# A change to a kernel

A Trainium2 kernel in Tile for eight cores. Each change is traced through the code before it is run; then its result is given, and at the end why.

## The inputs

From the reference program:

~~~python
kernel_name = 'mk_seq_preln_d1_jaxref_r4_e393f2'
~~~

The reference program's inputs, by name, type and shape, before any split over the cores:

~~~text
L0_attn_x: bfloat16 [32, 512, 256]
L0_attn_W_dq: bfloat16 [64, 256]
L0_attn_W_uq: bfloat16 [256, 64]
L0_attn_W_dkv: bfloat16 [64, 256]
L0_attn_W_uk: bfloat16 [256, 64]
L0_attn_W_uv: bfloat16 [256, 64]
L0_attn_W_o: bfloat16 [256, 256]
L0_ffn_weight: bfloat16 [256, 256]
L0_ffn_aux_weight1: bfloat16 [256, 256]
L0_ffn_aux_weight2: bfloat16 [256, 256]
L0_ffn_bias: bfloat16 [256]
~~~

## The kernel

This version passes the check below. Lines that stand in the diff are not repeated here, as marked.

~~~python
# ... lines 1 to 3 stand in the diff
AF = mybir.ActivationFunctionType
AX = mybir.AxisListType
F16, F32, BF16 = dt.float16, dt.float32, dt.bfloat16
NB, T, C, NH, HD, KVL = 4, 512, 256, 16, 16, 64
NEG = -60000.0
# ... lines 9 to 292 stand in the diff
~~~

## The check

Each version is built for the chip and then run in the instruction-level simulator with its race detector on. The run must end, and the outputs must be finite and agree with the reference within bounds. A version can fail by a data race, a semaphore race, a deadlock, NaN or inf, wrong values, a read of memory that it has not written, or a refusal by the build. The simulator fills memory that was never written with NaN and refuses most reads of bytes that still belong to an earlier tile. Tile gives a tile its slot at its first write; tiles of one tag take their slots in the order in which the code first writes them, while other ready work may be reordered; a deadlock over slots is found when the kernel is built. The race detector takes semaphore waits and drains, with what follows from them, as order. Queue order serves between TensorE's matmuls and transposes, except in the row-tile case below; on another engine it does not order a compute instruction's write after an earlier compute instruction's read, whatever the distance. It also counts as data races, when nothing orders them, two engines on one PSUM bank and 32-partition quadrant, reads included; two matmuls from different row tiles of one tiling mode into one bank and quadrant; and two Pool instructions in which different Q7 cores both read or both write the same 16 partitions, the cores being counted from each operand's start partition. A wait on an engine's compute instruction covers its earlier compute instructions. Most reads of SBUF or PSUM bytes last written under another tensor's name are refused, padding included.

## Change 1, to the kernel above

~~~diff
--- before.py
+++ after.py
@@ -1,3 +1,5 @@
+from collections import defaultdict
+from contextlib import ExitStack
 from concourse import mybir
 dt = mybir.dt
 ALU = mybir.AluOpType
@@ -9,284 +11,419 @@
 EPS = 1e-5
 def input_shard_spec():
     return {"L0_attn_x": (("core_a", "core_b", "hbm"), None, None)}
+LAG = 10
+NG = 6
+NQ = 4 * NB
 def kernel(tc, ins, outs):
+    with ExitStack() as es:
+        body(tc, ins, outs, es)
+def body(tc, ins, outs, es):
     nc = tc.nc
     out = outs[0]
     x = ins["L0_attn_x"]
-    with (
-        tc.sbuf_pool(name="cst", bufs=1) as cst,
-        tc.sbuf_pool(name="per", bufs=1) as per,
-        tc.sbuf_pool(name="wk", bufs=2) as wk,
-        tc.sbuf_pool(name="pt", bufs=3) as ptp,
-        tc.psum_pool(name="pmisc", bufs=2) as pmisc,
-        tc.psum_pool(name="psc", bufs=2) as psc,
-        tc.psum_pool(name="pst", bufs=2) as pst,
-    ):
-        xs = per.tile([128, NB, 4, C], BF16, name="xs")
-        for b in range(NB):
-            nc.sync.dma_start(out=xs[:, b], in_=x[b].rearrange("(j p) c -> p j c", p=128))
-        def load2(name, ap):
-            n, m = ap.shape
-            t = cst.tile([128, n // 128, m], BF16, name=name)
-            nc.scalar.dma_start(out=t[:], in_=ap.rearrange("(k p) m -> p k m", p=128))
-            return t
-        wdq = cst.tile([64, C], BF16, name="wdq")
-        nc.scalar.dma_start(out=wdq[:], in_=ins["L0_attn_W_dq"][:, :])
-        wuq = load2("wuq", ins["L0_attn_W_uq"])
-        wuk = load2("wuk", ins["L0_attn_W_uk"])
-        wdkv = cst.tile([64, C], BF16, name="wdkv")
-        nc.scalar.dma_start(out=wdkv[:], in_=ins["L0_attn_W_dkv"][:, :])
-        wuv = load2("wuv", ins["L0_attn_W_uv"])
-        wo = load2("wo", ins["L0_attn_W_o"])
-        w1 = load2("w1", ins["L0_ffn_weight"])
-        w2 = load2("w2", ins["L0_ffn_aux_weight1"])
-        w3 = load2("w3", ins["L0_ffn_aux_weight2"])
-        biast = cst.tile([128, C], BF16, name="biast")
-        nc.vector.memset(biast[:], 0.0)
-        nc.scalar.dma_start(out=biast[0:1, :], in_=ins["L0_ffn_bias"].rearrange("(o c) -> o c", o=1))
-        onesf = cst.tile([128, 512], F16, name="onesf")
-        nc.gpsimd.memset(onesf[:], 1.0)
-        ident = cst.tile([128, 128], F16, name="ident")
-        nc.gpsimd.affine_select(out=ident[:], in_=onesf[:, 0:128], pattern=[[1, 128]], base=0,
-                                channel_multiplier=-1, compare_op=ALU.is_equal, fill=0.0)
-        identb = cst.tile([128, 128], BF16, name="identb")
-        nc.vector.tensor_copy(out=identb[:], in_=ident[:])
-        bsel = cst.tile([128, 128], BF16, name="bsel")
-        nc.vector.memset(bsel[:], 0.0)
-        nc.vector.memset(bsel[0:1, :], 1.0)
-        zer = cst.tile([128, 512], F16, name="zer")
-        nc.vector.memset(zer[:], 0.0)
-        sel = cst.tile([128, 4, 128], F16, name="sel")
-        mskc = cst.tile([128, 4, 128], F16, name="mskc")
+    ET = mybir.EngineType
+    cst = es.enter_context(tc.sbuf_pool(name="cst", bufs=1))
+    per = es.enter_context(tc.sbuf_pool(name="per", bufs=1))
+    wk = es.enter_context(tc.sbuf_pool(name="wk", bufs=2))
+    ptp = es.enter_context(tc.sbuf_pool(name="pt", bufs=8))
+    psc = es.enter_context(tc.psum_pool(name="psc", bufs=2))
+    pst = es.enter_context(tc.psum_pool(name="pst", bufs=4))
+    es.enter_context(tc.manual_schedule(engines={ET.PE, ET.Activation, ET.DVE, ET.Pool, ET.SP}))
+    def pm(shape, dtype, name):
+        return pst.tile(shape, dtype, name=name, tag="b")
+    xs = per.tile([128, NB, 4, C], BF16, name="xs")
+    def load_x(b):
+        nc.sync.dma_start(out=xs[:, b], in_=x[b].rearrange("(j p) c -> p j c", p=128))
+    def load2(name, key):
+        ap = ins[key]
+        n, m = ap.shape
+        t = cst.tile([128, n // 128, m], BF16, name=name)
+        nc.sync.dma_start(out=t[:], in_=ap.rearrange("(k p) m -> p k m", p=128))
+        return t
+    wuq = load2("wuq", "L0_attn_W_uq")
+    wdq = cst.tile([64, C], BF16, name="wdq")
+    nc.sync.dma_start(out=wdq[:], in_=ins["L0_attn_W_dq"][:, :])
+    load_x(0)
+    wuk = load2("wuk", "L0_attn_W_uk")
+    wdkv = cst.tile([64, C], BF16, name="wdkv")
+    nc.sync.dma_start(out=wdkv[:], in_=ins["L0_attn_W_dkv"][:, :])
+    warm = cst.tile([128, 1], F32, name="warm")
+    nc.vector.memset(warm[:], 0.0)
+    nc.scalar.activation(out=warm[:], in_=warm[:], func=AF.Exp)
+    onesb = cst.tile([128, 128], BF16, name="onesb")
+    nc.vector.memset(onesb[:], 1.0)
+    onesf = cst.tile([128, 512], F16, name="onesf")
+    nc.vector.memset(onesf[:], 1.0)
+    negf = cst.tile([32, 512], F16, name="negf")
+    nc.vector.memset(negf[:], NEG)
+    zer = cst.tile([128, 32], F16, name="zer")
+    nc.vector.memset(zer[:], 0.0)
+    mhalf = cst.tile([128, 4], F32, name="mhalf")
+    nc.vector.memset(mhalf[:], -0.5)
+    bsel = cst.tile([128, 128], BF16, name="bsel")
+    nc.vector.memset(bsel[:], 0.0)
+    nc.vector.memset(bsel[0:1, :], 1.0)
+    biast = cst.tile([128, C], BF16, name="biast")
+    nc.vector.memset(biast[:], 0.0)
+    def select(out, in_, pattern, base, cm, op, fill):
+        nc.gpsimd.affine_select(out=out, in_=in_, pattern=pattern, base=base, channel_multiplier=cm,
+                                compare_op=op, fill=fill)
+    identb = cst.tile([128, 128], BF16, name="identb")
+    select(identb[:], onesb[:], [[1, 128]], 0, -1, ALU.is_equal, 0.0)
+    ident = cst.tile([128, 128], F16, name="ident")
+    select(ident[:], onesf[:, 0:128], [[1, 128]], 0, -1, ALU.is_equal, 0.0)
+    cq = cst.tile([32, 512], F16, name="cq")
+    ck = cst.tile([32, 512], F16, name="ck")
+    qPs = [per.tile([128, 4, T], F16, name=f"qP{u}") for u in range(2)]
+    kPs = [per.tile([128, 4, T], F16, name=f"kP{u}") for u in range(2)]
+    def code_rows(u):
+        for dst, src in ((qPs[u], cq), (kPs[u], ck)):
+            for r in range(4):
+                nc.sync.dma_start(out=dst[32 * r + 16:32 * r + 32],
+                                  in_=src[16:32, None, :].broadcast_to([16, 4, T]))
+    select(cq[:], onesf[0:32], [[1, 512]], 512, -32, ALU.is_ge, 0.0)
+    select(cq[:], cq[:], [[-1, 512]], -481, 32, ALU.is_ge, 0.0)
+    select(ck[:], negf[:], [[1, 512]], 480, -32, ALU.is_ge, 0.0)
+    select(ck[:], ck[:], [[0, 512]], -31, 1, ALU.not_equal, 1.0)
+    code_rows(0)
+    sel = cst.tile([128, 4, 128], F16, name="sel")
+    tri = cst.tile([128, 32], F16, name="tri")
+    triT = cst.tile([128, 32], F16, name="triT")
+    def fine_codes():
         for r in range(4):
             rs = slice(32 * r, 32 * r + 32)
-            nc.gpsimd.affine_select(out=sel[rs], in_=onesf[rs].rearrange("p (i t) -> p i t", i=4),
-                                    pattern=[[-32, 4], [1, 128]], base=0, channel_multiplier=-1,
-                                    compare_op=ALU.is_equal, fill=0.0)
-            nc.gpsimd.affine_select(out=mskc[rs], in_=zer[rs].rearrange("p (i t) -> p i t", i=4),
-                                    pattern=[[32, 4], [-1, 128]], base=0, channel_multiplier=1,
-                                    compare_op=ALU.is_ge, fill=NEG)
-        mskt = cst.tile([128, 4, 128], F16, name="mskt")
+            select(sel[rs], onesf[rs].rearrange("p (i t) -> p i t", i=4), [[-32, 4], [1, 128]], 0, -1,
+                   ALU.is_equal, 0.0)
+            select(tri[rs], zer[rs], [[-1, 32]], 0, 1, ALU.is_ge, NEG)
+    def fine_codes_t():
         for r in range(4):
             rs = slice(32 * r, 32 * r + 32)
-            nc.gpsimd.affine_select(out=mskt[rs], in_=zer[rs].rearrange("p (i t) -> p i t", i=4),
-                                    pattern=[[-32, 4], [1, 128]], base=0, channel_multiplier=-1,
-                                    compare_op=ALU.is_ge, fill=NEG)
-        onesrow = cst.tile([128, 1], F32, name="onesrow")
-        nc.vector.memset(onesrow[:], 0.0)
-        onec = cst.tile([128, 1], F32, name="onec")
-        nc.vector.memset(onec[:], 1.0)
-        for r in range(4):
-            rs = slice(32 * r, 32 * r + 32)
-            nc.gpsimd.affine_select(out=onesrow[rs], in_=onec[rs], pattern=[[1, 1]], base=16,
-                                    channel_multiplier=-1, compare_op=ALU.is_equal, fill=0.0)
-        mhalf = cst.tile([128, 4], F32, name="mhalf")
-        nc.vector.memset(mhalf[:], -0.5)
-        def pm(shape, dtype, name):
-            return pmisc.tile(shape, dtype, name=name, tag="m")
-        def transp(src, kin, name):
-            n = src.shape[2] // 128
-            t = cst.tile([128, n, kin * 128], BF16, name=name)
-            for a in range(n):
-                p = pm([128, kin, 128], BF16, "tp")
-                for k in range(kin):
-                    nc.tensor.transpose(p[:, k], src[:, k, a * 128:(a + 1) * 128], identb[:])
-                nc.vector.tensor_copy(out=t[:, a], in_=p[:].rearrange("p k m -> p (k m)"))
-            return t
-        wuqT = cst.tile([64, C], BF16, name="wuqT")
-        p = pm([64, 2, 128], BF16, "tp")
-        for k in range(2):
-            nc.tensor.transpose(p[:, k], wuq[:, k], identb[:])
-        nc.vector.tensor_copy(out=wuqT[:], in_=p[:].rearrange("p k m -> p (k m)"))
-        WQ = cst.tile([128, 2, NH, 32], F16, name="WQ")
-        WK = cst.tile([128, 2, NH, 32], F16, name="WK")
-        WV = cst.tile([128, 2, C], F16, name="WV")
-        nc.vector.memset(WQ[:], 0.0)
-        nc.vector.memset(WK[:], 0.0)
+            select(triT[rs], zer[rs], [[1, 32]], 0, -1, ALU.is_ge, NEG)
+    wuqT = cst.tile([64, C], BF16, name="wuqT")
+    WQ = cst.tile([128, 2, C], F16, name="WQ")
+    WK = cst.tile([128, 2, C], F16, name="WK")
+    WV = cst.tile([128, 2, C], F16, name="WV")
+    WF = cst.tile([128, 2, C], F16, name="WF")
+    AqT = cst.tile([128, 2, C], F16, name="AqT")
+    keffT = cst.tile([64, C], F16, name="keffT")
+    veff = cst.tile([64, C], F16, name="veff")
+    def transp2(src, dst):
+        p = pm([128, 2, 2, 128], BF16, "tp")
+        for a in range(2):
+            for k in range(2):
+                nc.tensor.transpose(p[:, a, k], src[:, k, a * 128:(a + 1) * 128], identb[:])
+        nc.scalar.copy(out=dst[:], in_=p[:].rearrange("p a k m -> p a (k m)"))
+    def two_halves(dst, lhs, rhs):
         p = pm([128, 2, C], F32, "wp")
         for k in range(2):
-            nc.tensor.matmul(p[:, k], lhsT=wdq[:, k * 128:(k + 1) * 128], rhs=wuqT[:], start=True, stop=True)
-        nc.vector.tensor_scalar(out=WQ[:, :, :, 0:16], in0=p[:].rearrange("p k (h d) -> p k h d", h=NH),
-                                scalar1=0.25, scalar2=None, op0=ALU.mult)
-        AqT = cst.tile([128, 2, C], F16, name="AqT")
-        p = pm([128, 2, C], F32, "wp")
-        for k in range(2):
-            nc.tensor.matmul(p[:, k], lhsT=wuqT[:, k * 128:(k + 1) * 128], rhs=wdq[:], start=True, stop=True)
-        nc.vector.tensor_copy(out=AqT[:], in_=p[:])
+            nc.tensor.matmul(p[:, k], lhsT=lhs[:, k * 128:(k + 1) * 128], rhs=rhs[:], start=True, stop=True)
+        return p
+    def contract(lhs, rhs):
         p = pm([64, C], F32, "wp")
         for k in range(2):
-            nc.tensor.matmul(p[:], lhsT=wuk[:, k], rhs=AqT[:, k], start=(k == 0), stop=(k == 1))
-        keffT = cst.tile([64, C], F16, name="keffT")
-        nc.vector.tensor_copy(out=keffT[:], in_=p[:])
+            nc.tensor.matmul(p[:], lhsT=lhs[:, k], rhs=rhs[:, k], start=(k == 0), stop=(k == 1))
+        return p
+    def full(lhs, rhs):
         p = pm([128, 2, C], F32, "wp")
+        for m in range(2):
+            for k in range(2):
+                nc.tensor.matmul(p[:, m], lhsT=lhs[:, k, m * 128:(m + 1) * 128], rhs=rhs[:, k],
+                                 start=(k == 0), stop=(k == 1))
+        return p
+    def ln_stats(src, j, mv, nm):
+        st = wk.tile([128, 6], F32, name="st" + nm)
+        nc.vector.bn_stats(out=st[:], in_=src[:, j])
+        nc.vector.bn_aggr(out=mv[:, j], in_=st[:])
+    def ln_rstd(mv, nm, js=slice(0, 4)):
+        rs = wk.tile([128, 4], F32, name="rs" + nm)
+        nc.gpsimd.tensor_scalar(out=rs[:, js], in0=mv[:, js, 1], scalar1=EPS, scalar2=None, op0=ALU.add)
+        nc.gpsimd.tensor_tensor(out=rs[:, js], in0=rs[:, js], in1=mhalf[:, js], op=ALU.pow)
+        return rs
+    def ln_apply(eng, xn, src, j, mv, rs):
+        eng.tensor_scalar(out=xn[:, j], in0=src[:, j], scalar1=mv[:, j, 0:1],
+                          scalar2=rs[:, j:j + 1], op0=ALU.subtract, op1=ALU.mult)
+    def ln_transpose(xn, xnT, copy):
+        pT = pm([128, 2, T], F16, "xT")
+        for j in range(4):
+            for k in range(2):
+                nc.tensor.transpose(pT[:, k, j * 128:(j + 1) * 128], xn[:, j, k * 128:(k + 1) * 128], ident[:])
+        copy(out=xnT[:], in_=pT[:])
+    state = {}
+    def a_alloc(b):
+        state[b] = dict(
+            qP=qPs[b % 2], kP=kPs[b % 2],
+            mv=wk.tile([128, 4, 2], F32, name="mv1"),
+            xn=wk.tile([128, 4, C], F16, name="xn1"),
+            xnT=wk.tile([128, 2, T], F16, name="xnT1"),
+            u={"q": wk.tile([128, 2, T], F16, name="qU"), "k": wk.tile([128, 2, T], F16, name="kU")},
+            V=wk.tile([128, 4, NH, 17], F16, name="V", bufs=3),
+            x2=wk.tile([128, 4, C], F32, name="x2", bufs=3),
+        )
+        nc.gpsimd.memset(state[b]["V"][:, :, :, 16:17], 1.0)
+        return state[b]
+    def a_proj(b, which, a, copy):
+        s = state[b]
+        u = s["u"][which]
+        dst = s["qP"] if which == "q" else s["kP"]
+        W = WQ if which == "q" else WK
+        p = pm([128, T], F32, "pj")
         for k in range(2):
-            nc.tensor.matmul(p[:, k], lhsT=wdkv[:, k * 128:(k + 1) * 128], rhs=keffT[:], start=True, stop=True)
-        nc.vector.tensor_copy(out=WK[:, :, :, 0:16], in_=p[:].rearrange("p k (h d) -> p k h d", h=NH))
-        woT = transp(wo, 2, "woT")
-        p = pm([64, C], F32, "wp")
-        for k in range(2):
-            nc.tensor.matmul(p[:], lhsT=wuv[:, k], rhs=woT[:, k], start=(k == 0), stop=(k == 1))
-        veff = cst.tile([64, C], F16, name="veff")
-        nc.vector.tensor_copy(out=veff[:], in_=p[:])
-        p = pm([128, 2, C], F32, "wp")
-        for k in range(2):
-            nc.tensor.matmul(p[:, k], lhsT=wdkv[:, k * 128:(k + 1) * 128], rhs=veff[:], start=True, stop=True)
-        nc.vector.tensor_copy(out=WV[:], in_=p[:])
-        def fold_ffn():
-            w1T = transp(w1, 2, "w1T")
-            W12T = cst.tile([128, 2, C], F16, name="W12T")
-            p = pm([128, 2, C], F32, "wp")
-            for m in range(2):
-                for k in range(2):
-                    nc.tensor.matmul(p[:, m], lhsT=w2[:, k, m * 128:(m + 1) * 128], rhs=w1T[:, k],
-                                     start=(k == 0), stop=(k == 1))
-            nc.vector.tensor_copy(out=W12T[:], in_=p[:])
-            WF = cst.tile([128, 2, C], F16, name="WF")
-            p = pm([128, 2, C], F32, "wp")
-            for m in range(2):
-                for k in range(2):
-                    nc.tensor.matmul(p[:, m], lhsT=W12T[:, k, m * 128:(m + 1) * 128], rhs=w3[:, k],
-                                     start=(k == 0), stop=(k == 1))
-            nc.vector.tensor_copy(out=WF[:], in_=p[:])
-            return WF
-        def layernorm(src, name):
-            st = wk.tile([128, 4, 6], F32, name="st" + name)
-            mv = wk.tile([128, 4, 2], F32, name="mv" + name)
+            nc.tensor.matmul(p[:], lhsT=W[:, k, a * 128:(a + 1) * 128], rhs=s["xnT"][:, k],
+                             start=(k == 0), stop=(k == 1))
+        copy(out=u[:, a], in_=p[:])
+        for q in range(2):
+            for r in range(4):
+                nc.sync.dma_start(out=dst[32 * r:32 * r + 16, 2 * a + q, :],
+                                  in_=u[64 * q + 16 * r:64 * q + 16 * r + 16, a, :])
+    def a_v(b, s2):
+        s = state[b]
+        p = pm([128, 2, C], F32, "pj")
+        for i in range(2):
+            st = 2 * s2 + i
+            for k in range(2):
+                nc.tensor.matmul(p[:, i], lhsT=s["xnT"][:, k, st * 128:(st + 1) * 128], rhs=WV[:, k],
+                                 start=(k == 0), stop=(k == 1))
+        nc.scalar.copy(out=s["V"][:, 2 * s2:2 * s2 + 2, :, 0:16], in_=p[:].rearrange("p s (h d) -> p s h d", h=NH))
+    def score(p, b, r, g, j):
+        qP, kP = state[b]["qP"], state[b]["kP"]
+        rs = slice(32 * r, 32 * r + 32)
+        kr = slice(32 * r, 32 * r + 31)
+        yield lambda: nc.tensor.matmul(p[:], lhsT=qP[kr, g, j * 128:(j + 1) * 128], rhs=kP[kr, g, 0:(j + 1) * 128],
+                                       start=True, stop=False, tile_position=(32 * r, 0))
+        for i in range(4):
+            c0 = j * 128 + 32 * i
+            yield lambda i=i, c0=c0: nc.tensor.matmul(p[:, c0:c0 + 32], lhsT=sel[rs, i], rhs=tri[rs],
+                                                      start=False, stop=(i == 3), tile_position=(32 * r, 0))
+    def reduce_max(out, in_):
+        nc.vector.tensor_reduce(out=out, in_=in_, axis=AX.X, op=ALU.max, negate=True)
+    def b_unit(n, k, nM):
+        b, g = divmod(n, 4)
+        p = psc.tile([128, 2, T], F32, name="sc")
+        if k < 4:
+            j, r0 = 3 - k // 2, 2 * (k % 2)
+            w = 128 * (j + 1)
+            ls = [list(score(p[:, h, 0:w], b, r0 + h, g, j)) for h in range(2)]
+            return ls, lambda: reduce_max(nM[:, r0:r0 + 2, j], p[:, :, 0:w])
+        j = 5 - k
+        w = 128 * (j + 1)
+        ls = [sum((list(score(p[:, h, i * w:(i + 1) * w], b, 2 * h + i, g, j)) for i in range(2)), [])
+              for h in range(2)]
+        return ls, lambda: reduce_max(nM[:, :, j].rearrange("p (h i) -> p h i", h=2),
+                                      p[:, :, 0:2 * w].rearrange("p h (i w) -> p h i w", i=2))
+    def b_finish(n, nM):
+        b, g = divmod(n, 4)
+        pT = pm([16, 128], F16, "mT")
+        nc.tensor.transpose(pT[:], nM[:].rearrange("p r j -> p (r j)"), ident[:])
+        mT = wk.tile([16, 128], F16, name="mTs")
+        nc.scalar.copy(out=mT[:], in_=pT[:])
+        for r in range(4):
+            nc.sync.dma_start(out=state[b]["qP"][32 * r + 31:32 * r + 32, g, :].rearrange("p (j t) -> p j t", j=4),
+                              in_=mT[4 * r:4 * r + 4, :])
+    UNITS = (((0, 0),), ((1, 0), (3, 384)), ((2, 0),))
+    def score_t(p, b, unit, r, g):
+        qP, kP = state[b]["qP"], state[b]["kP"]
+        rs = slice(32 * r, 32 * r + 32)
+        for i, off in unit:
+            w = T - i * 128
+            yield lambda i=i, off=off, w=w: nc.tensor.matmul(
+                p[:, off:off + w], lhsT=kP[rs, g, i * 128:(i + 1) * 128], rhs=qP[rs, g, i * 128:T],
+                start=True, stop=False, tile_position=(32 * r, 0))
+            for c in range(4):
+                c0 = off + 32 * c
+                yield lambda c=c, c0=c0: nc.tensor.matmul(
+                    p[:, c0:c0 + 32], lhsT=sel[rs, c], rhs=triT[rs],
+                    start=False, stop=(c == 3), tile_position=(32 * r, 0))
+    def c_unit(n, ui, r, heads):
+        b, g = divmod(n, 4)
+        unit = UNITS[ui]
+        p = pm([128, T], F32, "st")
+        tot = unit[-1][1] + T - unit[-1][0] * 128
+        e = ptp.tile([128, tot], F16, name=f"e{ui}")
+        for i, off in unit:
+            heads[r][i] = (e, off)
+        return list(score_t(p, b, unit, r, g)), lambda: nc.scalar.activation(out=e[:], in_=p[:, 0:tot], func=AF.Exp)
+    def pv(n, heads, po, rr):
+        b, g = divmod(n, 4)
+        V = state[b]["V"]
+        for r in rr:
             for j in range(4):
-                nc.vector.bn_stats(out=st[:, j], in_=src[:, j])
-                nc.vector.bn_aggr(out=mv[:, j], in_=st[:, j])
-            rs = wk.tile([128, 4], F32, name="rs" + name)
-            nm = wk.tile([128, 4], F32, name="nm" + name)
-            nc.gpsimd.tensor_scalar(out=rs[:], in0=mv[:, :, 1], scalar1=EPS, scalar2=None, op0=ALU.add)
-            nc.gpsimd.tensor_tensor(out=rs[:], in0=rs[:], in1=mhalf[:], op=ALU.pow)
-            nc.gpsimd.tensor_scalar(out=nm[:], in0=mv[:, :, 0], scalar1=-1.0, scalar2=None, op0=ALU.mult)
-            xn = wk.tile([128, 4, C], F16, name="xn" + name)
-            for j in range(4):
-                nc.gpsimd.tensor_scalar(out=xn[:, j], in0=src[:, j], scalar1=nm[:, j:j + 1],
-                                        scalar2=rs[:, j:j + 1], op0=ALU.add, op1=ALU.mult)
-            xnT = wk.tile([128, 2, T], F16, name="xnT" + name)
-            pT = pm([128, 2, T], F16, "xT")
-            for j in range(4):
-                for k in range(2):
-                    nc.tensor.transpose(pT[:, k, j * 128:(j + 1) * 128], xn[:, j, k * 128:(k + 1) * 128], ident[:])
-            nc.vector.tensor_copy(out=xnT[:], in_=pT[:])
-            return xnT
-        def stage_a(b):
-            xnT = layernorm(xs[:, b], "1")
-            qT = wk.tile([128, 4, T], F16, name="qT")
-            kT = wk.tile([128, 4, T], F16, name="kT")
-            for g in range(4):
-                p = pm([128, T], F32, "pj")
-                for k in range(2):
-                    nc.tensor.matmul(p[:], lhsT=WQ[:, k, 4 * g:4 * g + 4, :].rearrange("p h d -> p (h d)"),
-                                     rhs=xnT[:, k], start=(k == 0), stop=(k == 1))
-                nc.scalar.copy(out=qT[:, g], in_=p[:])
-                p = pm([128, T], F32, "pj")
-                for k in range(2):
-                    nc.tensor.matmul(p[:], lhsT=WK[:, k, 4 * g:4 * g + 4, :].rearrange("p h d -> p (h d)"),
-                                     rhs=xnT[:, k], start=(k == 0), stop=(k == 1))
-                nc.vector.tensor_scalar(out=kT[:, g], in0=p[:], scalar1=onesrow[:, 0:1], scalar2=None, op0=ALU.add)
-            V = wk.tile([128, 4, NH, 17], F16, name="V")
-            nc.gpsimd.memset(V[:, :, :, 16:17], 1.0)
-            for s2 in range(2):
-                p = pm([128, 2, C], F32, "pj")
-                for s in range(2):
-                    st = 2 * s2 + s
-                    for k in range(2):
-                        nc.tensor.matmul(p[:, s], lhsT=xnT[:, k, st * 128:(st + 1) * 128], rhs=WV[:, k],
-                                         start=(k == 0), stop=(k == 1))
-                nc.scalar.copy(out=V[:, 2 * s2:2 * s2 + 2, :, 0:16],
-                               in_=p[:].rearrange("p s (h d) -> p s h d", h=NH))
-            return qT, kT, V
-        def stage_b(qT, kT, g):
-            nM = wk.tile([128, 4, 4], F16, name="nM")
-            for j in range(4):
-                for r in range(4):
-                    n = (j + 1) * 128
-                    rs16 = slice(32 * r, 32 * r + 16)
-                    rs32 = slice(32 * r, 32 * r + 32)
-                    p = psc.tile([128, T], F32, name="sc")
-                    nc.tensor.matmul(p[:, 0:n], lhsT=qT[rs16, g, j * 128:(j + 1) * 128], rhs=kT[rs16, g, 0:n],
-                                     start=True, stop=False, tile_position=(32 * r, 0))
-                    for i in range(4):
-                        nc.tensor.matmul(p[:, j * 128 + 32 * i:n], lhsT=sel[rs32, i], rhs=mskc[rs32, i, 32 * i:128],
-                                         start=False, stop=(i == 3), tile_position=(32 * r, 0))
-                    nc.vector.tensor_reduce(out=nM[:, r, j:j + 1], in_=p[:, 0:n], axis=AX.X, op=ALU.max, negate=True)
-            pT = pm([16, 128], F16, "mT")
-            nc.tensor.transpose(pT[:], nM[:].rearrange("p r j -> p (r j)"), ident[:])
-            mT = wk.tile([16, 128], F16, name="mTs")
-            nc.scalar.copy(out=mT[:], in_=pT[:])
-            for r in range(4):
-                nc.sync.dma_start(out=qT[32 * r + 16:32 * r + 17, g, :].rearrange("p (j t) -> p j t", j=4),
-                                  in_=mT[4 * r:4 * r + 4, :])
-        def stage_c(qT, kT, V, g, y):
-            pts = []
-            for r2 in range(2):
-                row = []
-                for i in range(4):
-                    n = T - i * 128
-                    p = pst.tile([128, 2, T], F32, name="st")
-                    for rr in range(2):
-                        r = 2 * r2 + rr
-                        rs17 = slice(32 * r, 32 * r + 17)
-                        nc.tensor.matmul(p[:, rr, 0:n], lhsT=kT[rs17, g, i * 128:(i + 1) * 128],
-                                         rhs=qT[rs17, g, i * 128:T], start=True, stop=False,
-                                         tile_position=(32 * r, 0))
-                    for c in range(4):
-                        for rr in range(2):
-                            r = 2 * r2 + rr
-                            rs32 = slice(32 * r, 32 * r + 32)
-                            nc.tensor.matmul(p[:, rr, 0:32 * c + 32], lhsT=sel[rs32, c], rhs=mskt[rs32, c, 0:32 * c + 32],
-                                             start=False, stop=(c == 3), tile_position=(32 * r, 0))
-                    e = ptp.tile([128, 2, n], F16, name=f"e{i}")
-                    nc.scalar.activation(out=e[:], in_=p[:, :, 0:n], func=AF.Exp)
-                    row.append(e)
-                pts.append(row)
-            po = pm([128, 4, 4, 17], F32, "po")
-            for r in range(4):
-                for j in range(4):
-                    for i in range(j + 1):
-                        nc.tensor.matmul(po[:, j, r, :], lhsT=pts[r // 2][i][:, r % 2, (j - i) * 128:(j - i + 1) * 128],
-                                         rhs=V[:, i, 4 * g + r, :], start=(i == 0), stop=(i == j))
-            rec = wk.tile([128, 4, 4, 1], F32, name="rec")
-            nc.vector.reciprocal(out=rec[:], in_=po[:, :, :, 16:17])
-            nc.vector.tensor_tensor(out=y[:, :, 64 * g:64 * g + 64].rearrange("p j (h d) -> p j h d", h=4),
-                                    in0=po[:, :, :, 0:16], in1=rec[:].broadcast_to([128, 4, 4, 16]), op=ALU.mult)
-        def stage_d(b, y, WF):
-            x2 = wk.tile([128, 4, C], F32, name="x2")
-            for j in range(4):
-                nc.gpsimd.tensor_tensor(out=x2[:, j], in0=y[:, j], in1=xs[:, b, j], op=ALU.add)
-            xnT = layernorm(x2, "2")
-            ob = per.tile([128, 4, C], BF16, name=f"ob{b}")
-            th = wk.tile([128, 4, C], F16, name="th")
-            for s2 in range(2):
-                p = pm([128, 2, C], F32, "pj")
-                for s in range(2):
-                    j = 2 * s2 + s
-                    for k in range(2):
-                        nc.tensor.matmul(p[:, s], lhsT=xnT[:, k, j * 128:(j + 1) * 128], rhs=WF[:, k],
-                                         start=(k == 0), stop=False)
-                    nc.tensor.matmul(p[:, s], lhsT=bsel[:], rhs=biast[:], start=False, stop=True)
-                nc.scalar.activation(out=th[:, 2 * s2:2 * s2 + 2], in_=p[:], func=AF.Tanh)
-                for s in range(2):
-                    j = 2 * s2 + s
-                    nc.gpsimd.tensor_tensor(out=ob[:, j], in0=th[:, j], in1=x2[:, j], op=ALU.add)
-            every = per.tile([128, 8, 4 * C], BF16, name=f"every{b}")
-            with tc.collective(replica_groups=[list(range(8))], shared_outs=[every[:]], sems=1) as cc:
-                (recv,) = cc.sems
-                cc.remote_dma_broadcast_einops(every[:], ob[:].rearrange("p j c -> p (j c)"), remote_sem=recv,
-                                               repeat="R p f -> S p R f")
-                cc.wait_inc(recv, 16, acquire=[every[:]])
-            for r in range(8):
-                nc.sync.dma_start(out=out[NB * r + b].rearrange("(j p) c -> p j c", p=128),
-                                  in_=every[:, r].rearrange("p (j c) -> p j c", j=4))
-        WF = None
-        for b in range(NB):
-            qT, kT, V = stage_a(b)
-            y = wk.tile([128, 4, C], F32, name="y")
-            if b == 0:
-                WF = fold_ffn()
-            for g in range(4):
-                stage_b(qT, kT, g)
-                stage_c(qT, kT, V, g, y)
-            stage_d(b, y, WF)
+                for i in range(j + 1):
+                    e, off = heads[r][i]
+                    c0 = off + (j - i) * 128
+                    nc.tensor.matmul(po[:, j, r, :], lhsT=e[:, c0:c0 + 128], rhs=V[:, i, 4 * g + r, :],
+                                     start=(i == 0), stop=(i == j))
+    def pv_out(n, po, eng):
+        b, g = divmod(n, 4)
+        gs = slice(64 * g, 64 * g + 64)
+        rec = wk.tile([128, 4, 4, 1], F32, name="rec")
+        nc.vector.reciprocal(out=rec[:], in_=po[:, :, :, 16:17])
+        y = wk.tile([128, 4, 64], F32, name="y")
+        nc.vector.tensor_tensor(out=y[:].rearrange("p j (h d) -> p j h d", h=4),
+                                in0=po[:, :, :, 0:16], in1=rec[:].broadcast_to([128, 4, 4, 16]), op=ALU.mult)
+        eng.tensor_tensor(out=state[b]["x2"][:, :, gs], in0=y[:], in1=xs[:, b, :, gs], op=ALU.add)
+    def d_alloc(b):
+        state[b].update(
+            mv2=wk.tile([128, 4, 2], F32, name="mv2"),
+            xn2=wk.tile([128, 4, C], F16, name="xn2"),
+            xnT2=wk.tile([128, 2, T], F16, name="xnT2"),
+            th=wk.tile([128, 4, C], F16, name="th"),
+            ob=per.tile([128, 4, C], BF16, name=f"ob{b}"),
+        )
+    def d_ffn(b, s2, eng):
+        s = state[b]
+        p = pm([128, 2, C], F32, "pj")
+        for i in range(2):
+            j = 2 * s2 + i
+            for k in range(2):
+                nc.tensor.matmul(p[:, i], lhsT=s["xnT2"][:, k, j * 128:(j + 1) * 128], rhs=WF[:, k],
+                                 start=(k == 0), stop=False)
+            nc.tensor.matmul(p[:, i], lhsT=bsel[:], rhs=biast[:], start=False, stop=True)
+        sl = slice(2 * s2, 2 * s2 + 2)
+        nc.scalar.activation(out=s["th"][:, sl], in_=p[:], func=AF.Tanh)
+        eng.tensor_tensor(out=s["ob"][:, sl], in0=s["th"][:, sl], in1=s["x2"][:, sl], op=ALU.add)
+    def gather(b, js):
+        every = per.tile([128, 8, len(js) * C], BF16, name=f"every{b}_{js[0]}")
+        with tc.collective(replica_groups=[list(range(8))], shared_outs=[every[:]], sems=1) as cc:
+            (recv,) = cc.sems
+            cc.remote_dma_broadcast_einops(
+                every[:], state[b]["ob"][:, js[0]:js[-1] + 1].rearrange("p j c -> p (j c)"), remote_sem=recv,
+                repeat="R p f -> S p R f")
+            cc.wait_inc(recv, 16, acquire=[every[:]])
+        return every
+    def store(b, js, every):
+        for r in range(8):
+            nc.sync.dma_start(out=out[NB * r + b].rearrange("(j p) c -> p j c", p=128)[:, js[0]:js[-1] + 1],
+                              in_=every[:, r].rearrange("p (j c) -> p j c", j=len(js)))
+    s0 = a_alloc(0)
+    for j in range(4):
+        ln_stats(xs[:, 0], j, s0["mv"], "1")
+    rs = ln_rstd(s0["mv"], "1")
+    fine_codes()
+    for j in range(4):
+        ln_apply(nc.vector, s0["xn"], xs[:, 0], j, s0["mv"], rs)
+    p = pm([64, 2, 128], BF16, "tp")
+    for k in range(2):
+        nc.tensor.transpose(p[:, k], wuq[:, k], identb[:])
+    nc.scalar.copy(out=wuqT[:], in_=p[:].rearrange("p k m -> p (k m)"))
+    p = two_halves(AqT, wuqT, wdq)
+    nc.scalar.copy(out=AqT[:], in_=p[:])
+    p = two_halves(WQ, wdq, wuqT)
+    nc.scalar.mul(out=WQ[:], in_=p[:], mul=0.25)
+    p = contract(wuk, AqT)
+    nc.scalar.copy(out=keffT[:], in_=p[:])
+    ln_transpose(s0["xn"], s0["xnT"], nc.vector.tensor_copy)
+    p = two_halves(WK, wdkv, keffT)
+    nc.scalar.copy(out=WK[:], in_=p[:])
+    a_proj(0, "q", 0, nc.vector.tensor_copy)
+    a_proj(0, "k", 0, nc.scalar.copy)
+    a_proj(0, "q", 1, nc.vector.tensor_copy)
+    a_proj(0, "k", 1, nc.scalar.copy)
+    fine_codes_t()
+    wuv = load2("wuv", "L0_attn_W_uv")
+    wo = load2("wo", "L0_attn_W_o")
+    load_x(1)
+    w1 = load2("w1", "L0_ffn_weight")
+    w2 = load2("w2", "L0_ffn_aux_weight1")
+    w3 = load2("w3", "L0_ffn_aux_weight2")
+    nc.sync.dma_start(out=biast[0:1, :], in_=ins["L0_ffn_bias"].rearrange("(o c) -> o c", o=1))
+    code_rows(1)
+    load_x(2)
+    load_x(3)
+    fill = defaultdict(list)
+    def at(g, fn):
+        fill[g].append(fn)
+    woT = cst.tile([128, 2, C], BF16, name="woT")
+    w1T = cst.tile([128, 2, C], BF16, name="w1T")
+    W12T = cst.tile([128, 2, C], F16, name="W12T")
+    def evac(dst, mk):
+        p = mk()
+        nc.scalar.copy(out=dst[:], in_=p[:])
+    at(2, lambda: transp2(wo, woT))
+    at(3, lambda: evac(veff, lambda: contract(wuv, woT)))
+    at(4, lambda: evac(WV, lambda: two_halves(WV, wdkv, veff)))
+    at(5, lambda: a_v(0, 0))
+    at(6, lambda: a_v(0, 1))
+    at(7, lambda: transp2(w1, w1T))
+    at(8, lambda: evac(W12T, lambda: full(w2, w1T)))
+    at(9, lambda: evac(WF, lambda: full(W12T, w3)))
+    for b in range(1, NB):
+        g0 = 24 * (b - 1)
+        at(g0 + 2, lambda b=b: a_alloc(b))
+        for j in range(4):
+            at(g0 + 2 + j, lambda b=b, j=j: ln_stats(xs[:, b], j, state[b]["mv"], "1"))
+        at(g0 + 5, lambda b=b: state[b].update(rs=ln_rstd(state[b]["mv"], "1")))
+        for j in range(4):
+            at(g0 + 5, lambda b=b, j=j: ln_apply(nc.gpsimd, state[b]["xn"], xs[:, b], j, state[b]["mv"],
+                                                 state[b]["rs"]))
+        at(g0 + 9, lambda b=b: ln_transpose(state[b]["xn"], state[b]["xnT"], nc.scalar.copy))
+        for i, (which, a) in enumerate((("q", 0), ("k", 0), ("q", 1), ("k", 1))):
+            at(g0 + 11 + i + (1 if i > 1 else 0), lambda b=b, which=which, a=a: a_proj(b, which, a, nc.scalar.copy))
+        for s2 in range(2):
+            at(g0 + 18 + s2, lambda b=b, s2=s2: a_v(b, s2))
+    for b in range(NB - 1):
+        g0 = 24 * (b + 1) + LAG + 2
+        at(g0, lambda b=b: d_alloc(b))
+        for j in range(4):
+            at(g0 + 1 + j, lambda b=b, j=j: ln_stats(state[b]["x2"], j, state[b]["mv2"], "2"))
+        at(g0 + 4, lambda b=b: state[b].update(rs2=ln_rstd(state[b]["mv2"], "2")))
+        for j in range(4):
+            at(g0 + 4, lambda b=b, j=j: ln_apply(nc.gpsimd, state[b]["xn2"], state[b]["x2"], j, state[b]["mv2"],
+                                                 state[b]["rs2"]))
+        at(g0 + 8, lambda b=b: ln_transpose(state[b]["xn2"], state[b]["xnT2"], nc.scalar.copy))
+        for s2 in range(2):
+            at(g0 + 10 + s2, lambda b=b, s2=s2: d_ffn(b, s2, nc.gpsimd))
+        at(g0 + 12, lambda b=b: state[b].update(every=gather(b, range(4))))
+        at(g0 + 23 if b < NB - 2 else NG * NQ + LAG - 1, lambda b=b: store(b, range(4), state[b]["every"]))
+    nMs, heads = {}, {}
+    pos = {}
+    def pv_piece(n, half):
+        if half == 0:
+            pos[n] = pm([128, 4, 4, 17], F32, "po")
+        pv(n, heads[n], pos[n], (2 * half, 2 * half + 1))
+        if half == 1:
+            pv_out(n, pos[n], nc.gpsimd if n < NQ - 1 else nc.vector)
+    for n in range(NQ):
+        at(NG * n + NG, lambda n=n: b_finish(n, nMs[n]))
+        for half in range(2):
+            at(NG * n + LAG + NG + half, lambda n=n, half=half: pv_piece(n, half))
+    for gi in range(NG * NQ + LAG + 2):
+        lists, fins = [], []
+        if gi < NG * NQ:
+            n, k = divmod(gi, NG)
+            if k == 0:
+                nMs[n] = wk.tile([128, 4, 4], F16, name="nM")
+            ls, fin = b_unit(n, k, nMs[n])
+            lists += ls
+            fins.append(fin)
+        ci = gi - LAG
+        if 0 <= ci < NG * NQ:
+            n, k = divmod(ci, NG)
+            if k == 0:
+                heads[n] = [{} for _ in range(4)]
+            for r in ((2, 3) if k % 2 == 0 else (0, 1)):
+                l, fin = c_unit(n, k // 2, r, heads[n])
+                lists.append(l)
+                fins.append(fin)
+        while any(lists):
+            for l in lists:
+                if l:
+                    l.pop(0)()
+        for fin in fins:
+            fin()
+        for fn in fill[gi]:
+            fn()
+    b = NB - 1
+    s = state[b]
+    d_alloc(b)
+    for j in range(4):
+        ln_stats(s["x2"], j, s["mv2"], "2")
+    rs = ln_rstd(s["mv2"], "2")
+    for j in range(4):
+        ln_apply(nc.vector, s["xn2"], s["x2"], j, s["mv2"], rs)
+    ln_transpose(s["xn2"], s["xnT2"], nc.scalar.copy)
+    ev = []
+    for s2 in range(2):
+        d_ffn(b, s2, nc.vector)
+        ev.append(gather(b, range(2 * s2, 2 * s2 + 2)))
+    for s2 in range(2):
+        store(b, range(2 * s2, 2 * s2 + 2), ev[s2])
~~~

### Trace

1. Hunks in order.
 - Imports: `defaultdict` and `ExitStack`.
 - Constants: `LAG`, `NG`, `NQ`.
 - Pools: `psc` (2 buffers, now `[128, 2, T]` F32), `pst` (4 buffers, one tag "b" through `pm`), `ptp` with 8 buffers, and `manual_schedule` over five engines.
 - Masks: the coarse causal mask becomes code rows `cq`/`ck` in partitions 16 to 31 of each 32-row group of `qPs`/`kPs`. The fine mask becomes `sel` with `tri`/`triT`.
 - Projections: `a_proj` uses dense `WQ`/`WK`, and DMAs spread the heads to row groups.
 - Scores: `b_unit` fills two banks per `psc` tile, and `c_unit` fills one `pst` bank per head.
 - Tail: `pv`, `d_ffn`, `gather` and `store` are placed by `fill[gi]`.

2. PSUM space. A `psc` tile is 2 x 512 x 4 = 4096 B, two banks, so two buffers take 4 banks. `pst` takes four tiles of at most 2048 B: `wp` is 2 x 256 x 4 = 2048, `xT` is 2 x 512 x 2 = 2048, `po` is 272 x 4 = 1088. The sum is 8 banks, which fits exactly.

3. SBUF. `every` takes 3 x 16 KiB + 2 x 8 KiB = 64 KiB. `xs`, `qPs`, `kPs` and `ob` take 8 KiB each, 32 KiB in all. The `e` tiles take 8 x (1 + 1 + 0.5) = 20 KiB. `wk` and `cst` add some tens of KiB. The total is below 208 KiB.

4. Can `po` block the `pst` slots? `pv_piece` half 0 stands in `fill[6n+16]` and half 1 in `fill[6n+17]`. Between them come two `c_unit` tiles and at most one fill tile: `a_proj` where gi mod 24 is 11, or `d_ffn` where it is 23. That makes 1 + 2 + 1 = 4 tiles, so even strict rotation does not return to `po` before `pv_out` is written.

5. Can an `e` slot be retaken early? Each tag gets 4 tiles per n, and 8 buffers hold two n. The tiles of n+2 start at gi = 6n + 22, while the last read of n is at 6n + 17. The wait is on earlier instructions only.

6. Code rows. `cq` keeps 1 where t >= 32(p-16) and t <= 32(p-15)-1, so row p is one-hot for block p-16. `ck` holds `NEG` for t >= 32(p-15), the later blocks, and row 31 is set to 1.0. Score matmuls of `b_unit` use `kr`, 31 rows, so row 31 stays out of the maximum. `c_unit` uses all 32 rows after `b_finish` writes the negated maximum into `qP` row 31. For n, `b_finish` runs at gi = 6n + 6 and the first `c_unit` at 6n + 10. Rows 0 to 15 come from `a_proj`, and rows 16 to 31 from `code_rows`. All bytes have a writer before the first read.

7. Pool reads of `onesf`. The `ident` select reads 128 partitions, so core 2 reads partitions 32 to 47; `sel` with r=1 starts at partition 32, so core 0 reads the same ones. Is there an order? The second `cq` select reads `cq`, which the first wrote, partitions 0 to 31, so a Pool completion wait stands between; the wait covers the earlier `ident` select.

8. `c_unit` banks. Each head r has its own `p = pm([128, T], F32, "st")`. In unit `((1, 0), (3, 384))` both parts use `tile_position=(32 * r, 0)` with the same r, so one bank sees one row tile. The second `start=True` comes after the first part is complete, so clearing its bits loses no sum. A later tile in the slot waits for the Exp read of the earlier.

9. `b_unit`, k = 0 to 3. `ls = [list(score(p[:, h, 0:w], b, r0 + h, g, j)) for h in range(2)]`: bank h receives row tile r0 + h only. For k=0, j=3, w=512, bank 0 has row 0 and bank 1 has row 32. The two banks are written concurrently without conflict.

10. `b_unit`, k = 4 and 5. k=4: j=1, w=256; k=5: j=0, w=128. The list is `score(p[:, h, i * w:(i + 1) * w], b, 2 * h + i, g, j)` for i = 0, 1. With h=0, head 0 writes columns 0 to 255 of bank 0 at `tile_position=(0, 0)`, then head 1 writes columns 256 to 511 of the same bank at (32, 0). With h=1, heads 2 and 3 do the same in bank 1, from rows 64 and 96. All write 128 partitions, so all four quadrants coincide.

11. What orders head 0's last matmul against head 1's first? Each list has 10 entries, entries 0 to 4 for i=0 and 5 to 9 for i=1, popped round robin by `l.pop(0)()`. At gi=4 only two lists exist, so the sequence at the seam is list 0 entry 4 (row 0, bank 0), list 1 entry 4 (row 64, bank 1), list 0 entry 5 (row 32, bank 0). No evacuation stands there; `reduce_max` runs in `fin()` after both lists, and the slot wait of `p` falls on the first write.

12. Does a later trip supply an order? At gi=16, ci=6, so k=0 and the `c_unit` lists hold 5 entries of unit 0; their slot waits fall on entry 0, before the seam. Nothing makes TensorE wait between entries 4 and 5.

13. Does Tile add the wait? The column ranges are disjoint. The Trainium skill's PSUM page states that different row tiles are not able to access one bank at the same time and that software must synchronise them; it measured the collision for two TensorE writes from different row tiles into one bank and quadrant. Its TensorE page gives program-order completion for matmuls, yet the check explicitly excludes queue order across row tiles. Tile gives two TensorE instructions queue order only and leaves this case to separate PSUM tiles. Here one `psc` tile bank carries both heads, where the earlier kernel gave each its own tile.

14. Remaining places. `pv` and `d_ffn` use the full 128 rows, hence no row tiling. `gather` follows the earlier form, with a separate `every` for each call. No earlier build refusal shows in the printed lines.

15. Forecast: the run should report a PSUM conflict at gi=4, where rows 0 and 32 write bank 0 of one `sc` tile with no wait between. It recurs for every n at k=4 and k=5, on any schedule that follows the printed order. No other fault was found.

Verdict before the run: it fails with a data race (chance of passing: 9 in 100).

### Result

The version failed with a data race.

~~~text
concourse.bass_interp.WorkerRaceCondition: Worker process crashed during simulation: 1 (exit code 1), 2 (exit code 1), 3 (exit code 1), 4 (exit code 1), 5 (exit code 1), 6 (exit code 1), 7 (exit code 1), 8 (exit code 1)
Worker 1 raised bass_rust.PsumBankConflict: PSUM bank conflict (core 0): PE WRITE(sc_408) and the earlier PE WRITE(sc_408) both use PSUM bank 0, partitions 0-31, and nothing orders them: the earlier instruction is PE instruction #162 and engine PE is only synchronized with PE instructions through #120. PSUM collision: two Tensor Engine matmuls from different row tiles (stationary operands at SBUF partitions 0 and 32, tiling mode 32x128) write the same PSUM bank quadrant (partitions 0-127 and 0-127) without ordering. The PE array runs different row tiles of one tiling mode concurrently; on trn2 [cut]
Prior Instruction I-417 :  PE Matmult out=[dt.float32@sc_408_set+224:[[1024, 128], [1, 32]]] in=[dt.float16@tri_167_set:[[32, 32], [1, 32]], dt.float16@sel_166_set+384:[[512, 32], [1, 128]]] start_tensor_calc=False stop_tensor_calc=True tile_size=(32, 128) tile_position=(0, 0) ldweights=False  layer=timed_kernel
Current Instruction I-419 :  PE Matmult out=[dt.float32@sc_408_set+256:[[1024, 128], [1, 256]]] in=[dt.float16@kP0_150_set+65536:[[2048, 31], [1, 256]], dt.float16@qP0_148_set+65664:[[2048, 31], [1, 128]]] start_tensor_calc=True stop_tensor_calc=False tile_size=(32, 128) tile_position=(32, 0) ldweights=False  layer=timed_kernel
Prior Instruction Traceback:
File "kernel.py", line 19, in kernel
body(tc, ins, outs, es)
File "kernel.py", line 410, in body
l.pop(0)()
File "kernel.py", line 195, in <lambda>
yield lambda i=i, c0=c0: nc.tensor.matmul(p[:, c0:c0 + 32], lhsT=sel[rs, i], rhs=tri[rs],
~~~

## Trying a fix

Steps 10, 11 and 13 found this fault. `sc_408` is the k=4 tile at gi=4: I-417 ends head 0 at column 224 from row tile 0, and I-419 starts head 1 at column 256 from row tile 32, both in bank 0. PE instruction #162 is the earlier matmul, while waits reach only #120.

~~~diff
--- before.py
+++ after.py
@@ -205,10 +205,11 @@
             ls = [list(score(p[:, h, 0:w], b, r0 + h, g, j)) for h in range(2)]
             return ls, lambda: reduce_max(nM[:, r0:r0 + 2, j], p[:, :, 0:w])
-        j = 5 - k
-        w = 128 * (j + 1)
-        ls = [sum((list(score(p[:, h, i * w:(i + 1) * w], b, 2 * h + i, g, j)) for i in range(2)), [])
+        r0 = 2 * (k - 4)
+        ls = [list(score(p[:, h, 0:256], b, r0 + h, g, 1)) + list(score(p[:, h, 256:384], b, r0 + h, g, 0))
               for h in range(2)]
-        return ls, lambda: reduce_max(nM[:, :, j].rearrange("p (h i) -> p h i", h=2),
-                                      p[:, :, 0:2 * w].rearrange("p h (i w) -> p h i w", i=2))
+        def fin():
+            reduce_max(nM[:, r0:r0 + 2, 1], p[:, :, 0:256])
+            reduce_max(nM[:, r0:r0 + 2, 0], p[:, :, 256:384])
+        return ls, fin
     def b_finish(n, nM):
         b, g = divmod(n, 4)
~~~

Units 4 and 5 now take heads 0, 1 and heads 2, 3. Each bank holds one head's j=1 and j=0 scores, 256 + 128 = 384 of 512 columns, so one row tile writes it. The second `start=True` follows a finished group. Both units still precede `b_finish`, and all 16 entries of `nM` are written. Each unit gains one reduction but no tile. The risk is a later fault that the early stop at gi=4 hid. Chance of passing: 77 in 100.

The patched version passed the check.

The run confirms that the `b_unit` edit removes the reported conflict and that nothing behind gi=4 fails the check; it was not run on a chip. The patch cures the fault: each bank of an `sc` tile has one row tile as writer. It adds no wait and keeps two banks per unit. It gives up the single `reduce_max` per unit at k=4 and 5, which now use two.

## Why change 1 failed

The rule comes from the check's text and the Trainium skill's PSUM page: different row tiles of one tiling mode must not write one bank and quadrant unordered, and TensorE queue order does not serve. Disjoint columns do not help. Before the change each head's score had its own `psc` tile. A chip would be harmed if the two overlap: that page measured error 1004 at four or more columns per matmul, and these write 32 and 256.

The trace in hindsight. Steps 10, 11 and 13 decided it, and they hold: the shared bank, the seam with no evacuation, and the missing wait. Step 1 is inexact on the tail: for the last batch, `d_ffn`, `gather` and `store` stand after the `gi` loop and not in `fill[gi]`. The verdict does not rest on it.

The recounts hold too: 4+4 PSUM banks, 64 KiB of `every`, 20 KiB of `e` tiles, five matmuls per `score`, `po` with at most three other `pst` tiles, and `e` slots retaken from gi = 6n+22.

The first run stopped at gi=4, so it tested no later trip. The patched version ran them all, with the `onesf` reads of step 7 and the `pst` banks of step 8 unedited, and none was reported.

To carry over. When several heads' score matmuls are packed into one PSUM tile, list for each 2 KiB bank the stationary start partitions of its writers. Writes from two different row tiles of one tiling mode into one bank and quadrant need a wait or an explicit drain between them, even on disjoint columns and adjacent in the TensorE queue.
